# A change to a kernel

A Trainium2 kernel in raw Bass. Each change is traced through the code before it is run; then its result is given, and at the end why.

## The inputs

From the reference program:

~~~python
kernel_name = 'mk_adj_preln_d2_adj_r2_819f32'
~~~

The reference program's inputs, by name, type and shape:

~~~text
x: float32 [3327, 256]
adj: float32 [3327, 3327]
L0_gnn_W1: float32 [256, 64]
L0_gnn_W2: float32 [64, 64]
L0_gnn_W3: float32 [256, 64]
L0_gnn_U1: float32 [2, 256, 256]
L0_gnn_U2: float32 [2, 256, 256]
L0_gnn_U3: float32 [2, 256, 256]
L0_gnn_gamma: float32 [256]
L0_gnn_beta: float32 [256]
L1_gnn_weight: float32 [256, 256]
L1_gnn_bias: float32 [256]
L1_gnn_node_w: float32 [256, 1]
L1_gnn_edge_w: float32 [256, 256]
~~~

## The kernel

This version passes the check below. Parts that the changes do not touch are left out, as marked.

~~~python
from contextlib import ExitStack
import numpy as np
import concourse.bass as bass
from concourse import mybir
ALU = mybir.AluOpType
ACT = mybir.ActivationFunctionType
F32 = mybir.dt.float32
F16 = mybir.dt.float16
BF16 = mybir.dt.bfloat16
I8 = mybir.dt.int8
AX = mybir.AxisListType
P = 128
N = 3327
NT = -(-N // P)
NPAD = NT * P
D = 256
DA = 64
KC = D // P
HALF = NT // 2
CH = 512
NCH = -(-N // CH)
# ... lines 22 to 33 left out
LAST = TRIPLES - 1
# ... lines 35 to 38 left out
PIECES = (0, 7, 14, 20, 26)
NPIECE = len(PIECES) - 1
class Own:
    def __init__(self, eng, sem):
        self.eng, self.sem, self.base, self.n = eng, sem, 0, 0
    def start(self, base):
        self.base, self.n = base, 0
    def link(self, ins):
        self.n += 1
        ins.then_inc(self.sem, 1)
        self.eng.wait_ge(self.sem, self.base + self.n)
# ... lines 50 to 53 left out
def program(nc, x, adjT, adjR, W1T, W2, W3, U1, U2, U3, gamma, beta, weight, bias, edge_w, ident_in, out):
    with ExitStack() as ctx:
# ... lines 56 to 60 left out
        sc_d = scratch("sc_d", (NT, NCH - 1, P, CH))
        xb_d = scratch("xb_d", (P, NT, D))
        x1_d = scratch("x1_d", (P, NT, D))
        psum = [ctx.enter_context(nc.psum_tensor(f"bank{b}", [P, CH], F32)) for b in range(8)]
        def sb_in(stack):
            return lambda name, shape, dt: stack.enter_context(nc.sbuf_tensor(name, shape, dt))
        def sem_in(stack):
            held = []
            def sem(name):
                held.append(stack.enter_context(nc.semaphore(name)))
                return held[-1]
# ... lines 72 to 75 left out
                        for s in held:
                            pool.sem_clear(s)
            return sem, cleared
        sb = sb_in(ctx)
        ident = sb("ident", [P, P], F32)
        rinv = sb("rinv", [P, NT], F32)
        cinv = sb("cinv", [P, NT], F32)
        csum = sb("csum", [P, NT], F32)
# ... lines 84 to 95 stand in the diff
            held = ctx.enter_context(ExitStack())
            def kept(name, shape):
                return held.enter_context(nc.sbuf_tensor(name, shape, F32, side="right"))
            xab = kept("xab", [P, NT, D])
            last_row = kept("last_row", [P, NPAD])
            last_wT = kept("last_wT", [P, 2, CH])
            last_xa = kept("last_xa", [P, 2, D])
            last_rk = kept("last_rk", [P, 6])
            with ExitStack() as s1:
                sbs = sb_in(s1)
                x2 = sbs("x2", [P, NT, 2 * D], F32)
                layer_step(nc, sem_in, psum, sb_in, 1, later, x2, xab, locals())
        with ExitStack() as l1:
            sb1 = sb_in(l1)
            hth = sb1("hth", [P, KC, NPAD], F16)
            htl = sb1("htl", [P, KC, NPAD], F16)
            sup = sb1("sup", [P, NT, 2 * D], F16)
            natt_in = sb1("natt_in", [P, NT], F32)
            adj = sb1("e_adj", [P, 3, NPAD], F32)
            adj_in = [l1.enter_context(nc.semaphore(f"e_adj_in{i}")) for i in range(3)]
            phase_mid(nc, sem_in, psum, sb_in, locals())
            held.close()
            phase_edges(nc, sem_in, psum, sb_in, locals())
# ... lines 119 to 125 stand in the diff
    with ExitStack() as c:
        sb = sb_in(c)
        sem, cleared = sem_in(c)
# ... lines 129 to 134 stand in the diff
        mv = sb("h_mv", [P, NT, 2], F32)
        ve, inv, cor, nmr, power = (sb("h_" + n, [P, NT], F32) for n in ("ve", "inv", "cor", "nmr", "power"))
        x_in = [sem(f"h_x_in{i}") for i in range(NB)]
        S = {n: sem("h_" + n) for n in (
            "ident_in", "w12_in", "wk_in", "own_dve", "own_pool", "moments", "roots_ready", "consts", "h_ready", "w12_done", "w12_ready",
            "xt_done", "xt_ready", "qk_done", "k_high", "q_high", "qk_low", "q_kept")}
        c.callback(cleared)
        block = c.enter_context(nc.Block())
        @block.sync
        def _(sp):
            def load(i):
                tiles = slice(BATCH[i], BATCH[i + 1])
                sp.dma_start(xs[:, tiles, :], x[:, tiles, :]).then_inc(x_in[i], 16)
            load(0)
            load(1)
            sp.dma_start(ident[:], ident_in).then_inc(S["ident_in"], 16)
            sp.dma_start(w1t[:], W1T).then_inc(S["w12_in"], 16)
            sp.dma_start(w2[:], W2).then_inc(S["w12_in"], 16)
# ... lines 153 to 158 stand in the diff
        def _(pool):
            own = Own(pool, S["own_pool"])
            def inverse_roots(i):
                k = slice(BATCH[i], BATCH[i + 1])
                pool.wait_ge(S["moments"], BATCH[i + 1])
                r, v, w = inv[:, k], ve[:, k], cor[:, k]
                own.link(nc.gpsimd.tensor_scalar(v, mv[:, k, 1], EPS, None, ALU.add))
# ... lines 166 to 173 left out
            def keep(t):
                pool.wait_ge(S["q_high"], t + 1)
                nc.gpsimd.tensor_copy(qs[0:DA, t * P:(t + 1) * P], q16[0:DA, t % 4, :]).then_inc(S["q_kept"], 1)
# ... lines 177 to 184 left out
        def _(dve):
# ... lines 186 to 192 left out
            def low_parts(t):
                cols = slice(t * P, (t + 1) * P)
                dve.wait_ge(S["k_high"], t + 1)
                dve.wait_ge(S["q_high"], t + 1)
                nc.vector.tensor_tensor(kl2[:, cols], psK[t % 4][:, 0:P], kh2[:, cols], ALU.subtract)
                nc.vector.tensor_tensor(qs[DA:P, cols], psK[t % 4][DA:P, P:2 * P], q16[DA:P, t % 4, :], ALU.subtract).then_inc(S["qk_low"], 1)
# ... lines 199 to 208 left out
        def _(act):
# ... lines 210 to 213 left out
            def columns(t):
                act.wait_ge(S["xt_done"], t + 1)
                if t >= 2:
                    act.wait_ge(S["qk_done"], t - 1)
                nc.scalar.activation(xT[:, t % 2], psX[t % 3][:, 0:D].rearrange("p (c n) -> p c n", c=KC), ACT.Copy).then_inc(S["xt_ready"], 1)
            def high_parts(t):
                act.wait_ge(S["qk_done"], t + 1)
                nc.scalar.activation(kh2[:, t * P:(t + 1) * P], psK[t % 4][:, 0:P], ACT.Copy).then_inc(S["k_high"], 1)
                if t >= 4:
                    act.wait_ge(S["qk_low"], t - 3)
# ... lines 224 to 232 stand in the diff
                if 1 <= t <= NT:
                    columns(t - 1)
                if t >= 3:
                    high_parts(t - 3)
        @block.tensor
        def _(pe):
            def turn(t):
# ... lines 240 to 242 left out
                for k in range(KC):
                    last = nc.tensor.transpose(psX[t % 3][:, k * P:(k + 1) * P], hb[:, t, k * P:(k + 1) * P], ident[:])
                last.then_inc(S["xt_done"], 1)
            def project(t):
                pe.wait_ge(S["xt_ready"], t + 1)
                if t >= 4:
                    pe.wait_ge(S["qk_low"], t - 3)
                for n, w in enumerate((wk2, wq2)):
                    for k in range(KC):
                        last = nc.tensor.matmul(psK[t % 4][:, n * P:(n + 1) * P], w[:, k, :], xT[:, t % 2, k, :], start=(k == 0), stop=(k == KC - 1))
                last.then_inc(S["qk_done"], 1)
            pe.wait_ge(S["w12_in"], 32)
            for k in range(KC):
                last = nc.tensor.matmul(psW[:, k * DA:(k + 1) * DA], w1t[:, k * P:(k + 1) * P], w2[:], start=True, stop=True)
            last.then_inc(S["w12_done"], 1)
            pe.wait_ge(S["ident_in"], 16)
            for t in range(NT + 2):
# ... lines 260 to 267 stand in the diff
    def before(x):
        return min(max(x - start, 0), stop - start) * count // (stop - start)
    return range(before(b), before(b + 1))
def roles(g):
    return [r for r in (0, 1, 2) if 3 * g + r < NT]
def load_order(g):
    return [r for r in ((1, 0) if g == LAST else (2, 0, 1)) if r in roles(g)]
def home(g, r):
# ... lines 276 to 281 left out
def layer_step(nc, sem_in, psum, sb_in, s, qk, s_op, a_op, env):
    qs, kh2, kl2 = qk
    adjT, adjR, ident, csum, rinv, cinv = (env[n] for n in ("adjT", "adjR", "ident", "csum", "rinv", "cinv"))
    sxT_d, su_d, zu_d = (env[n] for n in ("sxT_d", "su_d", "zu_d"))
    U1, U2, U3 = env["U1"], env["U2"], env["U3"]
    SW = D * (s + 1)
    SN = SW + (1 - s)
    SX = NT if s == 0 else 0
    tag = f"s{s}_"
    NSLAB = 2 if s else 3
    RSX, RXA = (1, 2) if s else (6, 3)
# ... lines 293 to 295 left out
    DONE = [(g, r) for g in range(TRIPLES) for r in roles(g)]
    USES = []
    ITEMS = ("turn", "su", "zu", "qk") if s == 0 else ()
    for g in range(LAST):
        USES += [("quad", NGRP * (3 * g + r) + q) for r in roles(g) for q in range(NGRP)]
        USES += [(kind, 3 * g + r) for r in roles(g) for kind in ITEMS]
    for r in roles(LAST):
        USES += [("quad", NGRP * (3 * LAST + r) + q) for q in range(NGRP)]
        USES += [(kind, 3 * LAST + r) for kind in ITEMS]
    PLACE = {use: v for v, use in enumerate(USES)}
# ... lines 306 to 314 left out
    def attends_out(g, b):
        quads = NGRP * len(roles(g - 1)) if g else 0
        return [3 * (g - 1) + n // NGRP for n in due(b, 3, 3 + quads, quads) if n % NGRP == NGRP - 1] if g else []
    with ExitStack() as c:
        sb = sb_in(c)
        sem, cleared = sem_in(c)
        rows = [env["last_row"] if s == 1 and h == home(LAST, 1) else sb(f"{tag}rows{h}", [P, NPAD], F32) for h in range(6)]
# ... lines 322 to 324 left out
        wT = env["last_wT"] if s else sb(tag + "wT", [P, 2, CH], F32)
        sx_out = sb(tag + "sx_out", [P, RSX, SW], F32)
        xa_out = env["last_xa"] if s else sb(tag + "xa_out", [P, RXA, D], F32)
        mx = sb(tag + "mx", [P, 6, NCH], F32)
        nb, Z, target, mid, hit, mass, kept = (
            sb(tag + n, [P, 6], F32) for n in ("nb", "Z", "target", "mid", "hit", "mass", "kept"))
        rk = env["last_rk"] if s else sb(tag + "rk", [P, 6], F32)
        cnt, gap, over, sgn, fac, mean = (sb(tag + n, [P, 1], F32) for n in ("cnt", "gap", "over", "sgn", "fac", "mean"))
        u12 = sb(tag + "u12", [P, KC, 2 * D], F32)
        S = {n: sem(tag + n) for n in (
            "lg_done", "lg_free", "nb_ready", "exp_done", "w_ready", "rk_ready", "tr_done", "ev_done", "ax_done",
            "acc_free", "slab_used", "sa_free", "rows_zero", "a_eval", "a_begun", "a_over", "a_sgn", "a_fac", "a_mid",
            "weights")}
        if s == 0:
            strip = sb("strip", [P, 2, 7 * P], F32)
            strip_in = [sem(f"strip_in{i}") for i in range(2)]
            parts = sb("parts", [P, NT, 1 + NT], F32)
            u3 = sb("s0_u3", [P, KC, 2 * D], F32)
# ... lines 343 to 355 stand in the diff
            x2_in = [sem(f"s1_x2_in{i}") for i in range(NPIECE)]
            S.update({n: sem(tag + n) for n in (
                "xab_in", "c_own", "cinv_ready", "x2_ready", "xb_laid", "xb_added", "front_added", "back_added")})
            xa_added = [sem(f"{tag}xa_added{i}") for i in range(2)]
        slab_in = [sem(f"{tag}slab_in{i}") for i in range(NSLAB)]
        mass_done = [sem(f"{tag}mass{r}") for r in range(2)]
        begun, mid_ready, hit_ready = ([sem(f"{tag}{n}{r}") for r in range(2)] for n in ("begun", "mid", "hit"))
# ... lines 363 to 365 left out
        def row(g, r):
            return rows[home(g, r)][:, 0:N]
        def wide_row(g, r):
            return rows[home(g, r)][:]
        def rest(g, r):
            return rows[home(g, r)][:, N:NPAD]
        def w2d(ap):
# ... lines 373 to 378 stand in the diff
        def _(sp):
            def strips(i):
                t, p = divmod(i, NPIECE)
                n = PIECES[p + 1] - PIECES[p]
                if i >= NSLAB:
                    sp.wait_ge(S["slab_used"], i - NSLAB + 1)
                sp.dma_start(slab[:, i % NSLAB, 0:n, :], adjT[t, :, PIECES[p]:PIECES[p + 1], :]).then_inc(slab_in[i % NSLAB], 16)
                if s == 0:
                    if i >= 2:
                        sp.wait_ge(S["slab_used"], i - 1)
                    sp.dma_start(strip[:, i % 2, 0:n * P], adjR[t, :, PIECES[p] * P:PIECES[p + 1] * P]).then_inc(strip_in[i % 2], 16)
                elif p == 0:
                    if t >= 2:
                        sp.wait_ge(S["slab_used"], NPIECE * (t - 1))
                    sp.dma_start(xT[:, t % 2], sxT_d[t]).then_inc(xt_in[t % 2], 16)
            if s == 1:
                for n in ("xt_stored", "su_stored", "zu_stored"):
                    sp.wait_ge(env["kept_in"][n], 16 * NT)
                for p in range(NPIECE):
                    tiles = slice(PIECES[p], PIECES[p + 1])
                    sp.dma_start(s_op[:, tiles, :], su_d[tiles].rearrange("t p d -> p t d")).then_inc(x2_in[p], 16)
            for i in range(NSLAB):
                strips(i)
            sp.dma_start(u12[:, :, 0:D], w2d(U1[1 - s])).then_inc(S["weights"], 16)
            sp.dma_start(u12[:, :, D:2 * D], w2d(U2[1 - s])).then_inc(S["weights"], 16)
            if s == 0:
                for k in range(2):
                    sp.dma_start(u3[:, :, k * D:(k + 1) * D], w2d(U3[k])).then_inc(S["weights"], 16)
            else:
# ... lines 408 to 413 stand in the diff
                pool.wait_ge(S["sa_free"], 2 * t + 2)
                pool.dma_start(zu_d[t, :, 0:D], sx_out[:, 0, 0:D], accum_op=ALU.add).then_inc(S["front_added"], 16)
                pool.wait_ge(S["front_added"], 16 * (t + 1))
                pool.dma_start(zu_d[t, :, 0:D], sx_out[:, 0, D:2 * D], accum_op=ALU.add).then_inc(S["back_added"], 16)
            def add_attended(f):
                pool.wait_ge(S["acc_free"], f + 1)
# ... lines 420 to 428 stand in the diff
                pool.dma_start(env["xb_d"], env["beta"].unsqueeze(1).to_broadcast([P, NT, D]), accum_op=ALU.add).then_inc(S["xb_added"], 16)
                pool.wait_ge(env["kept_in"]["zu_stored"], 16 * NT)
                for g in range(TRIPLES):
                    for b in range(2 * BISECT):
                        for n in attends_out(g, b):
                            add_attended(n)
                        for t in SWEPT.get((g, b), []):
# ... lines 436 to 442 left out
        def _(act):
# ... lines 444 to 448 left out
            def begin(g, r):
                act.wait_ge(S["exp_done"], LOADS.index((g, r)) + 1)
                nc.scalar.activation(st(target, g, 2), st(Z, g, r), ACT.Copy, scale=2.0 * P_NUC - 1.0).then_inc(S["a_begun"], 1)
                nc.scalar.activation(st(mid, g, 2), st(Z, g, r), ACT.Copy, scale=-LEAST * 2.0 ** LOG_STEP).then_inc(S["a_begun"], 1)
                act.wait_ge(S["a_begun"], 2 * (g + 1))
            def sides(g, it):
                up, down = rate(it)
                last = -1.0 if it + 1 == BISECT else 1.0
                nc.scalar.activation(fac[:], st(mid, g, 2), ACT.Copy, scale=last * (down - up) / 2).then_inc(S["a_fac"], 1)
                nc.scalar.activation(mean[:], st(mid, g, 2), ACT.Copy, scale=last * (down + up) / 2).then_inc(S["a_fac"], 1)
# ... lines 459 to 469 left out
            def evacuate(n):
# ... lines 471 to 474 left out
                nc.scalar.activation(wT[:, n % 2, 0:w], bank_of("quad", n)[:, 0:w], ACT.Copy).then_inc(S["ev_done"], 1)
            def attended(f):
# ... lines 477 to 482 left out
                nc.scalar.activation(xa_out[:, f % RXA], psA[f % 2][:, 0:D], ACT.Copy, scale=rk[:, f % 6:f % 6 + 1]).then_inc(S["acc_free"], 1)
            def swept(t):
# ... lines 485 to 490 left out
                if s == 0:
                    nc.scalar.activation(parts[:, t, :], psS[t % 2][:, D:SN + NT], ACT.Copy).then_inc(S["col_done"], 1)
                    nc.scalar.activation(sx_out[:, t % RSX], psS[t % 2][:, 0:SW], ACT.Copy).then_inc(S["sa_free"], 1)
                else:
                    act.wait_ge(S["cinv_ready"], 1)
                    for k, rate_of in enumerate((rinv, cinv)):
                        nc.scalar.activation(sx_out[:, 0, k * D:(k + 1) * D], psS[t % 2][:, k * D:(k + 1) * D], ACT.Copy,
                                             scale=rate_of[:, t:t + 1]).then_inc(S["sa_free"], 1)
            def columns(t):
                act.wait_ge(S["turned"], t + 1)
                if t >= 1:
                    act.wait_ge(S["qk_done"], t)
                    act.wait_ge(S["xt_stored"], 16 * t)
                nc.scalar.activation(xT[:], bank_of("turn", t).rearrange("p (c n) -> p c n", n=P), ACT.Copy).then_inc(S["xt_ready"], 1)
            def send_columns(t):
                act.wait_ge(S["xt_ready"], t + 1)
                act.dma_start(sxT_d[t], flat(xT[:, 0:KC, :])).then_inc(S["xt_stored"], 16)
            def mixed(t):
                act.wait_ge(S["su_done"], t + 1)
                act.wait_ge(S["rinv_ready"], t // 3 + 1)
                if t >= 1:
                    act.wait_ge(S["su_stored"], 16 * t)
                nc.scalar.activation(su_out[:, 0:D], bank_of("su", t)[:, 0:D], ACT.Copy, scale=rinv[:, t:t + 1]).then_inc(S["su_taken"], 1)
                nc.scalar.activation(su_out[:, D:2 * D], bank_of("su", t)[:, D:2 * D], ACT.Copy).then_inc(S["su_taken"], 1)
            def send_mixed(t):
                act.wait_ge(S["su_taken"], 2 * (t + 1))
                act.dma_start(su_d[t], su_out[:]).then_inc(S["su_stored"], 16)
            def mixed_attended(t):
                act.wait_ge(S["zu_done"], t + 1)
                if t >= 1:
                    act.wait_ge(S["zu_stored"], 16 * t)
                nc.scalar.activation(zu_out[:], bank_of("zu", t)[:], ACT.Copy).then_inc(S["zu_taken"], 1)
            def send_attended(t):
                act.wait_ge(S["zu_taken"], t + 1)
# ... lines 525 to 535 stand in the diff
                if after == 2:
                    send_columns(t)
                if after == 3:
                    mixed(t)
                if after == 4:
                    send_mixed(t)
                    mixed_attended(t)
                if after == 5:
# ... lines 544 to 549 left out
            def fill(g, b):
                if g >= 1:
                    quads = NGRP * len(roles(g - 1))
# ... lines 553 to 558 left out
                if s == 0 and g >= 1:
                    for r in roles(g - 1):
                        item(3 * (g - 1) + r, b - TURN - STRIDE * r)
                if g + 1 < TRIPLES:
                    when = (20, 29, 37)[-len(roles(g + 1)):]
# ... lines 564 to 593 left out
            for r in roles(LAST)[:2 - s]:
# ... lines 595 to 597 left out
        def _(dve):
            def take(n):
                l, ch = divmod(n, NCH)
                g, r = LOADS[l]
                w = chunk_width(ch)
                if ch == 0 and g >= 2:
                    old = next(q for q in roles(g - 2) if home(g - 2, q) == home(g, r))
# ... lines 605 to 608 left out
            def highest(l):
                g, r = LOADS[l]
                dve.wait_ge(S["lg_free"], NCH * (l + 1))
# ... lines 612 to 680 left out
                nc.vector.reciprocal(rk[:, f % 6:f % 6 + 1], kept[:, f % 6:f % 6 + 1]).then_inc(S["rk_ready"], 1)
            def row_sums(g):
                n = len(roles(g))
                dve.wait_ge(S["col_done"], 3 * g + n)
                nc.vector.tensor_scalar(parts[:, 3 * g:3 * g + n, 0], parts[:, 3 * g:3 * g + n, 0], 1e-12, None, ALU.max).then_inc(S["rsum_ready"], 1)
            def row_rates(g):
                n = len(roles(g))
# ... lines 688 to 698 stand in the diff
                nc.vector.tensor_scalar(csum[:], csum[:], 1e-12, None, ALU.max).then_inc(S["c_own"], 1)
                dve.wait_ge(S["c_own"], 2)
                nc.vector.reciprocal(cinv[:], csum[:]).then_inc(S["cinv_ready"], 1)
            def scale_operand(p):
                n = PIECES[p + 1] - PIECES[p]
                dve.wait_ge(S["cinv_ready"], 1)
                dve.wait_ge(x2_in[p], 16)
# ... lines 706 to 708 left out
            if s == 1:
                for n in ("xt_stored", "su_stored", "zu_stored"):
                    dve.wait_ge(env["kept_in"][n], 16 * NT)
# ... lines 712 to 715 left out
            for n in range(3 * NCH):
                take(n)
                if n % NCH == NCH - 1:
                    highest(n // NCH)
            def between(g, b):
                if g >= 1 and b == 2:
                    cut(g - 1, 2)
                if g >= 1 and b == 3:
                    for q in roles(g - 1):
                        scale(3 * (g - 1) + q)
                if s == 0 and g >= 1:
# ... lines 727 to 730 left out
                    for q in roles(g - 1):
# ... lines 732 to 737 left out
                if g + 1 < TRIPLES:
                    loads = len(roles(g + 1))
                    start = 35 - 9 * loads
                    for n in due(b - 1, start, 35, NCH * loads):
                        if n % NCH == NCH - 1:
                            highest(3 * (g + 1) + n // NCH)
                    for n in due(b, start, 35, NCH * loads):
                        take(3 * NCH * (g + 1) + n)
# ... lines 746 to 760 left out
            for e in range(2 * BISECT - FIRST_PART):
# ... lines 762 to 765 left out
                if e == 2:
                    cut(LAST - 1, 2)
                    for q in roles(LAST - 1):
# ... lines 769 to 787 left out
            if s == 0:
                low_parts(3 * LAST + 1)
        @block.tensor
        def _(pe):
            def logits(n):
                l, ch = divmod(n, NCH)
                g, r = LOADS[l]
                t = 3 * g + r
# ... lines 796 to 801 stand in the diff
                nc.tensor.matmul(psL[n % 2][:, 0:w], lhs, kl2[:, cols], start=False, stop=True).then_inc(S["lg_done"], 1)
            def sweep(i, half):
                t, p = divmod(i, NPIECE)
                middle = (PIECES[p] + PIECES[p + 1]) // 2
                blocks = range(middle, PIECES[p + 1]) if half else range(PIECES[p], middle)
                acc = psS[t % 2][:, 0:SN]
                whole = psS[t % 2][:, 0:SN + SX]
                if s == 1 and t == 0:
                    pe.wait_ge(S["x2_ready"], p + 1)
                if p == 0 and half == 0:
# ... lines 812 to 814 left out
                    if s == 1:
# ... lines 816 to 818 left out
                        for k in range(KC):
                            nc.tensor.matmul(acc, xT[:, t % 2, k * P:(k + 1) * P], u12[:, k, :], start=False, stop=False)
                pe.wait_ge(slab_in[i % NSLAB], 16 * (i // NSLAB + 1))
                for j in blocks:
                    ins = nc.tensor.matmul(acc, slab[:, i % NSLAB, j - PIECES[p], :], s_op[:, j, 0:SN], start=False, stop=(j == NT - 1))
                if s == 0:
                    pe.wait_ge(strip_in[i % 2], 16 * (i // 2 + 1))
                    for j in blocks:
                        k = j - PIECES[p]
                        ins = nc.tensor.matmul(psS[t % 2][:, SN + j:SN + j + 1], strip[:, i % 2, k * P:(k + 1) * P], s_op[:, 0, D:SN],
                                               start=False, stop=(j == NT - 1), skip_group_check=True)
                if half:
                    ins.then_inc(S["slab_used"], 1)
            def claim(kind, i):
                v = PLACE[kind, i]
                if v >= 2:
                    old, j = USES[v - 2]
                    if old == "quad":
                        pe.wait_ge(S["ev_done"], j + 1)
                    if old == "turn":
                        pe.wait_ge(S["xt_ready"], j + 1)
                    if old == "su":
                        pe.wait_ge(S["su_taken"], 2 * (j + 1))
# ... lines 842 to 848 stand in the diff
                g, r = DONE[f]
                if q == 0:
                    pe.wait_ge(S["w_ready"], f + 1)
                bank = claim("quad", n)
                for k, j in enumerate(group_blocks(q)):
                    ins = nc.tensor.transpose(bank[:, k * P:(k + 1) * P], rows[home(g, r)][:, j * P:(j + 1) * P], ident[:])
                ins.then_inc(S["tr_done"], 1)
            def attend(n):
# ... lines 857 to 862 left out
                for k, j in enumerate(group_blocks(q)):
                    ins = nc.tensor.matmul(psA[f % 2][:, 0:D], wT[:, n % 2, k * P:(k + 1) * P], a_op[:, j, 0:D],
                                           start=(j == 0), stop=(j == NT - 1))
                ins.then_inc(S["ax_done"], 1)
            def turn(t):
                pe.wait_ge(S["sa_free"], t + 1)
                pe.wait_ge(S["acc_free"], t + 1)
                bank = claim("turn", t)
                for k in range(KC):
                    nc.tensor.transpose(bank[:, k * P:(k + 1) * P], sx_out[:, t % RSX, k * P:(k + 1) * P], ident[:])
                for k in range(KC):
                    ins = nc.tensor.transpose(bank[:, (KC + k) * P:(KC + k + 1) * P], xa_out[:, t % RXA, k * P:(k + 1) * P], ident[:])
                ins.then_inc(S["turned"], 1)
            def mix_swept(t):
# ... lines 877 to 879 left out
                bank = claim("su", t)
                for k in range(KC):
                    ins = nc.tensor.matmul(bank[:], xT[:, k, :], u12[:, k, :], start=(k == 0), stop=(k == KC - 1))
                ins.then_inc(S["su_done"], 1)
            def mix_attended(t):
                bank = claim("zu", t)
                nc.tensor.matmul(bank[:], xT[:, KC, :], u3[:, 0, :], start=True, stop=False)
                nc.tensor.matmul(bank[:, 0:D], ident[:], s_op[:, t, 0:D], start=False, stop=False, skip_group_check=True)
# ... lines 888 to 896 stand in the diff
                logits(n)
            def item(t, after):
                if after == 0:
                    turn(t)
                if after == 2:
                    mix_swept(t)
                if after == 3:
# ... lines 904 to 906 left out
            for g in range(TRIPLES):
                for b in range(BEATS):
                    if g + 1 < TRIPLES:
                        loads = len(roles(g + 1))
                        for n in due(b, 34 - 9 * loads, 34, NCH * loads):
                            logits(3 * NCH * (g + 1) + n)
                    if g >= 1:
                        first = 3 * NGRP * (g - 1)
                        quads = NGRP * len(roles(g - 1))
# ... lines 916 to 919 left out
                        if s == 0:
                            for r in roles(g - 1):
# ... lines 922 to 924 left out
            for r in roles(LAST)[:2 - s]:
# ... lines 926 to 935 left out
def phase_mid(nc, sem_in, psum, sb_in, env):
    ident, zu_d, xb_d, x1_d = env["ident"], env["zu_d"], env["xb_d"], env["x1_d"]
    hth, htl, sup, natt_in = (env[n] for n in ("hth", "htl", "sup", "natt_in"))
# ... lines 939 to 942 left out
    psT, psE, psW = psum[0:2], psum[2:4], psum[4:8]
    PAIR = 2 * P
    xab, last_row, last_wT, last_xa, last_rk = (env[n] for n in ("xab", "last_row", "last_wT", "last_xa", "last_rk"))
# ... lines 946 to 949 left out
    with ExitStack() as c:
        sb = sb_in(c)
        sem, cleared = sem_in(c)
        wt = sb("m_wt", [P, KC, D + 1], F32)
        ew = sb("m_ew", [P, KC, D], F32)
# ... lines 955 to 958 left out
        hT = sb("m_hT", [P, 2, KC, PAIR], F32)
# ... lines 960 to 963 left out
        t_in = [sem(f"m_tin{i}") for i in range(RING)]
        x1_stored = [sem(f"m_x1_stored{i}") for i in range(6)]
        S = {n: sem("m_" + n) for n in (
# ... lines 967 to 970 left out
        block = c.enter_context(nc.Block())
        @block.sync
        def _(sp):
            def w2d(ap):
                return ap.rearrange("(c p) n -> p c n", p=P)
            def load(t):
                u = t % RING
                if t == NT - 1:
                    sp.wait_ge(S["last_added"], 16)
                sp.dma_start(tin[:, u, 0, :], zu_d[t, :, 0:D]).then_inc(t_in[u], 16)
                sp.dma_start(tin[:, u, 1, :], xb_d[:, t, :]).then_inc(t_in[u], 16)
            load(0)
            load(1)
            sp.dma_start(gam[:], env["gamma"]).then_inc(S["norm_in"], 16)
            for t in range(2, RING):
                load(t)
            sp.dma_start(ew[:], w2d(env["edge_w"])).then_inc(S["weights"], 16)
            sp.dma_start(wt[:], w2d(env["weight"])).then_inc(S["weights"], 16)
            for t in range(NT):
                sp.wait_ge(S["x1_ready"], t + 1)
                sp.dma_start(x1_d[:, t, :], x1[:, t % 6]).then_inc(x1_stored[t % 6], 16)
                if t + RING < NT:
                    load(t + RING)
                if t in (6, 10, 14):
                    k = (t - 6) // 4
                    sp.dma_start(env["adj"][:, k], env["adjR"][k]).then_inc(env["adj_in"][k], 16)
            for u in range(6):
                sp.wait_ge(x1_stored[u], 16 * len(range(u, NT, 6)))
# ... lines 999 to 1027 left out
        def _(dve):
            done = 0
            def moments(i, w, of):
                nonlocal done
                for k in range(2):
                    nc.vector.bn_stats(stat[:, w + k], of[k]).then_inc(S["measured"], 1)
                for k in range(2):
                    done += 1
                    dve.wait_ge(S["measured"], done)
# ... lines 1037 to 1045 left out
            def normalize(j):
                cell = j % CELLS
                dve.wait_ge(S["roots_ready"], j + 1)
                for k in range(2):
                    y = tin[:, (2 * j + k) % RING, 0]
                    nc.vector.scalar_tensor_tensor(out=y, in0=y, scalar=mv[:, cell, k, 0:1], in1=gam[:],
                                                   op0=ALU.subtract, op1=ALU.mult).then_inc(S["centred"], 1)
# ... lines 1053 to 1063 left out
            def low_parts(i):
                cols = slice(2 * i * P, 2 * i * P + PAIR)
                dve.wait_ge(S["edge_high"], i + 1)
                nc.vector.tensor_tensor(htl[:, :, cols], psE[i % 2][:].rearrange("p (c n) -> p c n", c=KC), hth[:, :, cols],
                                        ALU.subtract).then_inc(S["edge_taken"], 1)
                for t in (2 * i, 2 * i + 1):
                    dve.wait_ge(S["node_high"], t + 1)
                    nc.vector.tensor_tensor(sup[:, t, D:2 * D], psW[t % 4][:, 0:D], sup[:, t, 0:D], ALU.subtract)
                    nc.vector.tensor_copy(natt_in[:, t:t + 1], psW[t % 4][:, D:D + 1]).then_inc(S["node_taken"], 1)
# ... lines 1073 to 1082 left out
        def _(act):
# ... lines 1084 to 1091 left out
            def columns(i):
# ... lines 1093 to 1095 left out
                nc.scalar.activation(hT[:, i % 2], psT[i % 2][:].rearrange("p (c n) -> p c n", c=KC), ACT.Copy).then_inc(S["ht_ready"], 1)
            def high_parts(i):
                cols = slice(2 * i * P, 2 * i * P + PAIR)
                act.wait_ge(S["edge_done"], i + 1)
                nc.scalar.activation(hth[:, :, cols], psE[i % 2][:].rearrange("p (c n) -> p c n", c=KC), ACT.Copy).then_inc(S["edge_high"], 1)
                for t in (2 * i, 2 * i + 1):
                    act.wait_ge(S["node_done"], t + 1)
                    nc.scalar.activation(sup[:, t, 0:D], psW[t % 4][:, 0:D], ACT.Copy).then_inc(S["node_high"], 1)
            for q in range(NGRP):
# ... lines 1105 to 1108 left out
                nc.scalar.activation(last_wT[:, q % 2, 0:w], psL[q % 2][:, 0:w], ACT.Copy).then_inc(S["last_kept"], 1)
            act.wait_ge(S["last_summed"], NGRP)
            nc.scalar.activation(last_xa[:, 1], psA[:, 0:D], ACT.Copy, scale=last_rk[:, (NT - 1) % 6:(NT - 1) % 6 + 1]).then_inc(S["last_scaled"], 1)
# ... lines 1112 to 1124 left out
        def _(pe):
            def turn(i):
                if i >= 2:
                    pe.wait_ge(S["ht_ready"], i - 1)
                for t in (2 * i, 2 * i + 1):
                    pe.wait_ge(S["h2_ready"], t + 1)
                    for k in range(KC):
# ... lines 1132 to 1134 left out
            def project(i):
# ... lines 1136 to 1140 left out
                for d in range(KC):
                    for k in range(KC):
                        last = nc.tensor.matmul(psE[i % 2][:, d * PAIR:(d + 1) * PAIR], ew[:, k, d * P:(d + 1) * P], hT[:, i % 2, k, :],
                                                start=(k == 0), stop=(k == KC - 1))
                last.then_inc(S["edge_done"], 1)
                for t in (2 * i, 2 * i + 1):
                    if t >= 4:
                        pe.wait_ge(S["node_taken"], t - 3)
                    rows = slice((t % 2) * P, (t % 2) * P + P)
                    for k in range(KC):
                        last = nc.tensor.matmul(psW[t % 4][:, 0:D + 1], hT[:, i % 2, k, rows], wt[:, k, :], start=(k == 0), stop=(k == KC - 1))
                    last.then_inc(S["node_done"], 1)
            def last_blocks(q):
                if q >= 2:
                    pe.wait_ge(S["last_kept"], q - 1)
                for k, j in enumerate(group_blocks(q)):
                    last = nc.tensor.transpose(psL[q % 2][:, k * P:(k + 1) * P], last_row[:, j * P:(j + 1) * P], ident[:])
                last.then_inc(S["last_turned"], 1)
            def last_sums(q):
                pe.wait_ge(S["last_kept"], q + 1)
                for k, j in enumerate(group_blocks(q)):
# ... lines 1162 to 1177 left out
KEPT = [(t, ch) for t in range(NT) for ch in range(own_chunk(t) + 1, NCH)]
MIRRORED = [(t, ch) for t in range(NT) for ch in range(own_chunk(t))]
def phase_edges(nc, sem_in, psum, sb_in, env):
    ident, adjR, x1_d, out = env["ident"], env["adjR"], env["x1_d"], env["out"]
    hth, htl, sup, natt_in = (env[n] for n in ("hth", "htl", "sup", "natt_in"))
    adj, adj_in = env["adj"], env["adj_in"]
# ... lines 1184 to 1186 left out
    HALF = 4
    PEN = (0, 2 * CH, 4 * CH, N)
    STAGES = 4
    SLOTS = 6
    sc_d = env["sc_d"]
    with ExitStack() as c:
        sb = sb_in(c)
        sem, cleared = sem_in(c)
        stage = sb("e_stage", [P, STAGES, CH], F32)
        ring = sb("e_ring", [P, SLOTS, CH], F32)
        em = sb("e_rows", [P, 3, NPAD], F32)
        pen = sb("e_pen", [P, 2, NPAD], BF16)
        wh = sb("e_wh", [P, 4, CH], F16)
        wl = sb("e_wl", [P, 4, CH], F16)
# ... lines 1201 to 1208 left out
        na = {n: sem("e_node_" + n) for n in ("cut", "top", "all_top", "shift", "exps", "total", "inverse", "done")}
        S = {n: sem("e_" + n) for n in (
            "bias_in", "lg_done", "lg_free", "nb_ready", "exp_done", "w_ready", "tr_done", "hi_done", "lo_done",
            "ax_done", "fac_ready", "xr_ready", "out_ready", "zero", "pen_ready", "kept", "top_ready")}
        ring_in = [sem(f"e_ring_in{i}") for i in range(SLOTS)]
        put = [sem(f"e_put{i}") for i in range(STAGES)]
        xr_in, stored = ([sem(f"e_{n}{i}") for i in range(2)] for n in ("xr_in", "stored"))
        c.callback(cleared)
        block = c.enter_context(nc.Block())
        @block.sync
        def _(sp):
            for t in range(2):
                sp.dma_start(xr[:, t], x1_d[:, t, :]).then_inc(xr_in[t], 16)
            sp.dma_start(bias[:], env["bias"]).then_inc(S["bias_in"], 16)
            def put_aside(t, ch):
                i = KEPT.index((t, ch))
                blocks = range(ch * CH // P, min(NT, (ch + 1) * CH // P))
                cols = slice(t * P % CH, t * P % CH + P)
                sp.wait_ge(S["kept"], i + 1)
                sp.dma_start(sc_d[blocks[0]:blocks[-1] + 1, own_chunk(t), :, cols].rearrange("b p j -> p b j"),
                             stage[:, i % STAGES, 0:P * len(blocks)].rearrange("p (b j) -> p b j", j=P)).then_inc(put[i % STAGES], 16)
            def fetch(t, ch):
                m = MIRRORED.index((t, ch))
                for k in range(CH // P):
                    i = KEPT.index((ch * CH // P + k, own_chunk(t)))
                    sp.wait_ge(put[i % STAGES], 16 * (i // STAGES + 1))
                if m >= SLOTS:
                    t0, ch0 = MIRRORED[m - SLOTS]
                    sp.wait_ge(S["lg_done"], NCH * t0 + ch0 + 1)
                sp.dma_start(ring[:, m % SLOTS], sc_d[t, ch]).then_inc(ring_in[m % SLOTS], 16)
            for t in range(NT):
                for q in range(NCH):
                    if (t, q) in KEPT:
                        put_aside(t, q)
                    for ch in range(NCH):
                        if (t + 1, ch) in MIRRORED and min(ch + 2, NCH - 1) == q:
# ... lines 1245 to 1263 left out
        def _(act):
# ... lines 1265 to 1273 left out
            def keep(t, ch):
                i, n = KEPT.index((t, ch)), NCH * t + ch
# ... lines 1276 to 1279 left out
                nc.scalar.activation(stage[:, i % STAGES, 0:w], psL[n % 2][:, 0:w], ACT.Copy).then_inc(S["kept"], 1)
# ... lines 1281 to 1284 left out
            for ch in range(1, NCH):
# ... lines 1286 to 1292 left out
            for ch in range(EARLY, NCH):
                keep(1, ch)
            for t in range(NT):
                for q in range(NGRP):
# ... lines 1297 to 1301 left out
                    nc.scalar.activation(wh[:, n % 4, 0:w], psT[n % 4][:, 0:w], ACT.Copy).then_inc(S["hi_done"], 1)
# ... lines 1303 to 1314 left out
        def _(dve):
            def penalty(t, part):
                cols = slice(PEN[part], PEN[part + 1])
                dve.wait_ge(adj_in[t % 3], 16 * (t // 3 + 1))
                if t >= 2:
                    dve.wait_ge(S["lg_free"], NCH * (t - 1))
                nc.vector.tensor_scalar(pen[:, t % 2, cols], adj[:, t % 3, cols], 0.0, NEG_BIG, ALU.is_le, ALU.mult).then_inc(S["pen_ready"], 1)
            def take(t, ch):
                n = NCH * t + ch
# ... lines 1324 to 1331 left out
                cols = slice(ch * CH, ch * CH + w)
                nc.vector.tensor_tensor(em[:, t % 3, cols], psL[n % 2][:, 0:w], pen[:, t % 2, cols], ALU.add).then_inc(S["lg_free"], 1)
            def top(t, part):
                cols = slice(HALF * CH, N) if part else slice(0, HALF * CH)
                dve.wait_ge(S["lg_free"], NCH * t + (NCH if part else HALF))
                nc.vector.tensor_reduce(mx[:, t % 2, part:part + 1], em[:, t % 3, cols], AX.X, ALU.max).then_inc(S["top_ready"], 1)
# ... lines 1338 to 1340 left out
            def take_on(t, ch):
# ... lines 1342 to 1344 left out
                if ch == NCH - 1:
# ... lines 1346 to 1365 left out
            for ch in range(NCH):
# ... lines 1367 to 1369 left out
            for ch in range(NCH):
# ... lines 1371 to 1376 left out
            for t in range(NT):
                if t == 1:
# ... lines 1379 to 1381 left out
                    nc.vector.tensor_scalar(natt[:], natt[:], col[:, 5:6], None, ALU.mult).then_inc(na["done"], 1)
                    dve.wait_ge(na["done"], 1)
                for q in range(NGRP):
# ... lines 1385 to 1387 left out
                    nc.vector.tensor_tensor(wl[:, n % 4, 0:w], psT[n % 4][:, 0:w], wh[:, n % 4, 0:w], ALU.subtract).then_inc(S["lo_done"], 1)
# ... lines 1389 to 1396 left out
        def _(pe):
            def mirror(t, ch):
                n, m = NCH * t + ch, MIRRORED.index((t, ch))
                pe.wait_ge(S["lg_free"], n - 1)
                pe.wait_ge(ring_in[m % SLOTS], 16 * (m // SLOTS + 1))
                for k in range(CH // P):
                    blk = slice(k * P, (k + 1) * P)
                    ins = nc.tensor.transpose(psL[n % 2][:, blk], ring[:, m % SLOTS, blk], ident[:])
                ins.then_inc(S["lg_done"], 1)
            def scores(t, ch):
                n = NCH * t + ch
                w = min(CH, NPAD - ch * CH)
                rows, cols = slice(t * P, (t + 1) * P), slice(ch * CH, ch * CH + w)
                if n >= 2:
                    pe.wait_ge(S["lg_free"], n - 1)
                bank = psL[n % 2][:, 0:w]
                for i, (lhs, rhs) in enumerate(((hth, hth), (hth, htl), (htl, hth))):
                    for k in range(KC):
                        ins = nc.tensor.matmul(bank, lhs[:, k, rows], rhs[:, k, cols], start=(i + k == 0), stop=(i + k == 3))
                ins.then_inc(S["lg_done"], 1)
            def transposes(t, q):
# ... lines 1418 to 1422 left out
                for k, j in enumerate(group_blocks(q)):
                    ins = nc.tensor.transpose(psT[n % 4][:, k * P:(k + 1) * P], em[:, t % 3, j * P:(j + 1) * P], ident[:])
                ins.then_inc(S["tr_done"], 1)
            def attend(t, q):
# ... lines 1427 to 1431 left out
                for k, j in enumerate(group_blocks(q)):
                    blk = slice(k * P, (k + 1) * P)
                    nc.tensor.matmul(acc, wh[:, n % 4, blk], sup[:, j, 0:D], start=(j == 0), stop=False)
                    nc.tensor.matmul(acc, wh[:, n % 4, blk], sup[:, j, D:2 * D], start=False, stop=False)
                    ins = nc.tensor.matmul(acc, wl[:, n % 4, blk], sup[:, j, 0:D], start=False, stop=(j == NT - 1))
                ins.then_inc(S["ax_done"], 1)
            pe.wait_ge(S["zero"], 1)
            for t in range(AHEAD):
                for ch in range(NCH):
# ... lines 1441 to 1452 left out
def kernel(**inputs):
# ... lines 1454 to 1462 left out
    arrays = {
# ... lines 1464 to 1467 left out
        "W2": a["L0_gnn_W2"], "W3": a["L0_gnn_W3"],
# ... lines 1469 to 1481 left out
~~~

## The check

Each version is built for the chip and then run in the instruction-level simulator with its race detector on. The run must end, and the outputs must be finite and agree with the reference within bounds. A version can fail by a data race, a semaphore race, a deadlock, NaN or inf, wrong values, a read of memory that it has not written, or a refusal by the build. The simulator fills memory that was never written with NaN and refuses most reads of bytes that still belong to an earlier tile.

## Change 1, to the kernel above

~~~diff
--- before.py
+++ after.py
@@ -84,12 +84,11 @@
         with ExitStack() as l0:
             sb0 = sb_in(l0)
             later = [sb0(n, [P, NPAD], F16) for n in ("qs1", "kh1", "kl1")]
-            kept_in = {n: l0.enter_context(nc.semaphore("s0_" + n)) for n in ("xt_stored", "su_stored", "zu_stored")}
+            kept_in = {n: l0.enter_context(nc.semaphore("s0_" + n)) for n in ("xt_stored", "su_stored", "zu_stored", "kq_spread0", "kq_spread1", "kq_last")}
             with ExitStack() as s0:
                 sbs = sb_in(s0)
                 qs, kh2, kl2 = (sbs(n, [P, NPAD], F16) for n in ("qs0", "kh0", "kl0"))
-                wq2 = sbs("wq2", [P, KC, P], F32)
-                wk2 = sbs("wk2", [P, KC, P], F32)
+                wkq = sbs("wkq", [P, KC, P], F32)
                 hb = sbs("hb", [P, NT, HROW], F32)
                 phase_h(nc, sem_in, psum, sb_in, locals())
                 layer_step(nc, sem_in, psum, sb_in, 0, (qs, kh2, kl2), hb, hb, locals())
@@ -119,7 +118,7 @@
 def phase_h(nc, sem_in, psum, sb_in, env):
     x, W1T, W2, W3, ident_in = env["x"], env["W1T"], env["W2"], env["W3"], env["ident_in"]
     ident, hb = env["ident"], env["hb"]
-    qs, kh2, kl2, wq2, wk2 = (env[n] for n in ("qs", "kh2", "kl2", "wq2", "wk2"))
+    qs, kh2, kl2, wkq = (env[n] for n in ("qs", "kh2", "kl2", "wkq"))
     BATCH = (0, 2, 6, 10, 14, 18, 22, 26)
     NB = len(BATCH) - 1
     psW, psX, psK = psum[0], psum[1:4], psum[4:8]
@@ -129,6 +128,8 @@
         xs = sb("xs", [P, NT, D], F32)
         xT = sb("xT", [P, 2, KC, P], F32)
         q16 = sb("q16", [P, 4, P], F16)
+        wq2 = sb("wq2", [P, KC, P], F32)
+        wk2 = sb("wk2", [P, KC, P], F32)
         w1t = sb("w1t", [DA, D], F32)
         w2 = sb("w2", [DA, DA], F32)
         stat = sb("h_stat", [P, NT, 6], F32)
@@ -153,6 +154,7 @@
             for half in range(2):
                 sp.dma_start(wk2[:, :, half * DA:(half + 1) * DA],
                              W3.rearrange("(c p) n -> p c n", p=P)).then_inc(S["wk_in"], 16)
+            sp.dma_start(wkq[:, :, 0:DA], W3.rearrange("(c p) n -> p c n", p=P)).then_inc(S["wk_in"], 16)
             for i in range(2, NB):
                 load(i)
         @block.gpsimd
@@ -224,9 +226,8 @@
                     act.wait_ge(S["q_kept"], t - 3)
                 nc.scalar.activation(q16[:, t % 4, :], psK[t % 4][:, P:2 * P], ACT.Copy).then_inc(S["q_high"], 1)
             act.wait_ge(S["w12_done"], 1)
-            for half in range(2):
-                nc.scalar.activation(wq2[:, :, half * DA:(half + 1) * DA],
-                                     psW[:, 0:KC * DA].rearrange("p (c n) -> p c n", c=KC), ACT.Copy).then_inc(S["w12_ready"], 1)
+            for half in (wq2[:, :, 0:DA], wq2[:, :, DA:P], wkq[:, :, DA:P]):
+                nc.scalar.activation(half, psW[:, 0:KC * DA].rearrange("p (c n) -> p c n", c=KC), ACT.Copy).then_inc(S["w12_ready"], 1)
             for t in range(NT + 3):
                 if t < NT:
                     positive(t)
@@ -260,8 +261,8 @@
                 if t < NT:
                     turn(t)
                 if t == 2:
-                    pe.wait_ge(S["wk_in"], 32)
-                    pe.wait_ge(S["w12_ready"], 2)
+                    pe.wait_ge(S["wk_in"], 48)
+                    pe.wait_ge(S["w12_ready"], 3)
                 if t >= 2:
                     project(t - 2)
 def due(b, start, stop, count):
@@ -343,13 +344,14 @@
             xT = sb("s0_xT", [P, 2 * KC, P], F32)
             su_out = sb("s0_su_out", [P, 2 * D], F32)
             zu_out = sb("s0_zu_out", [P, 2 * D], F32)
-            q16 = sb("s0_q16", [P, P], F16)
+            kq16 = sb("s0_kq16", [P, 2, 2, P], F16)
             S.update(env["kept_in"])
-            wq2, wk2 = env["wq2"], env["wk2"]
+            wkq = env["wkq"]
+            kq_spread = [S["kq_spread0"], S["kq_spread1"]]
             qs1, kh1, kl1 = env["later"]
             S.update({n: sem(tag + n) for n in (
                 "col_done", "csum_done", "rsum_ready", "rinv_ready", "turned", "xt_ready", "su_done", "su_taken",
-                "zu_done", "zu_taken", "qk_done", "k_high", "q_high", "qk_low", "q_kept")})
+                "zu_done", "zu_taken", "qk_done", "kq_high", "kq_low")})
         else:
             xT = sb("s1_xT", [P, 2, D], F32)
             xt_in = [sem(f"s1_xt_in{i}") for i in range(2)]
@@ -373,6 +375,16 @@
             return ap.rearrange("(c p) n -> p c n", p=P)
         def bank_of(kind, i):
             return psT[PLACE[kind, i] % 2]
+        def spread_high(queue, t, done):
+            cols = slice(t * P, (t + 1) * P)
+            queue.wait_ge(S["kq_high"], t + 1)
+            for to, rows_of in ((kh1[0:DA, cols], slice(0, DA)), (kh1[DA:P, cols], slice(0, DA)), (qs1[0:DA, cols], slice(DA, P))):
+                queue.dma_start(to, kq16[rows_of, t % 2, 0, :]).then_inc(done, 16)
+        def spread_low(queue, t, done):
+            cols = slice(t * P, (t + 1) * P)
+            queue.wait_ge(S["kq_low"], t + 1)
+            for to, rows_of in ((kl1[0:DA, cols], slice(0, DA)), (kl1[DA:P, cols], slice(0, DA)), (qs1[DA:P, cols], slice(DA, P))):
+                queue.dma_start(to, kq16[rows_of, t % 2, 1, :]).then_inc(done, 16)
         c.callback(cleared)
         block = c.enter_context(nc.Block())
         @block.sync
@@ -408,6 +420,10 @@
                 sp.dma_start(a_op[:], zu_d[:, :, D:2 * D].rearrange("t p d -> p t d")).then_inc(S["xab_in"], 16)
             for i in range(NSLAB, NPIECE * NT):
                 strips(i)
+            if s == 0:
+                for t in range(3 * LAST, NT):
+                    spread_high(sp, t, S["kq_last"])
+                    spread_low(sp, t, S["kq_last"])
         @block.gpsimd
         def _(pool):
             def add_swept(t):
@@ -420,9 +436,9 @@
                 pool.wait_ge(S["back_added"], 16 * (f + 1))
                 pool.dma_start(zu_d[f, :, 0:D], xa_out[:, f % 2], accum_op=ALU.add).then_inc(xa_added[f % 2], 16)
             if s == 0:
-                for t in range(NT):
-                    pool.wait_ge(S["q_high"], t + 1)
-                    nc.gpsimd.tensor_copy(qs1[0:DA, t * P:(t + 1) * P], q16[0:DA, :]).then_inc(S["q_kept"], 1)
+                for t in range(3 * LAST):
+                    spread_high(pool, t, kq_spread[t % 2])
+                    spread_low(pool, t, kq_spread[t % 2])
             else:
                 pool.dma_start(env["xb_d"], env["x"]).then_inc(S["xb_laid"], 16)
                 pool.wait_ge(S["xb_laid"], 16)
@@ -525,11 +541,9 @@
                 act.dma_start(zu_d[t], zu_out[:]).then_inc(S["zu_stored"], 16)
             def high_parts(t):
                 act.wait_ge(S["qk_done"], t + 1)
-                nc.scalar.activation(kh1[:, t * P:(t + 1) * P], bank_of("qk", t)[:, 0:P], ACT.Copy).then_inc(S["k_high"], 1)
-                if t >= 1:
-                    act.wait_ge(S["qk_low"], t)
-                    act.wait_ge(S["q_kept"], t)
-                nc.scalar.activation(q16[:], bank_of("qk", t)[:, P:2 * P], ACT.Copy).then_inc(S["q_high"], 1)
+                if t >= 2:
+                    act.wait_ge(kq_spread[t % 2], 96 * (t // 2))
+                nc.scalar.activation(kq16[:, t % 2, 0, :], bank_of("qk", t)[:, 0:P], ACT.Copy).then_inc(S["kq_high"], 1)
             def item(t, after):
                 if after == 1:
                     columns(t)
@@ -688,11 +702,8 @@
                 dve.wait_ge(S["rsum_ready"], g + 1)
                 nc.vector.reciprocal(rinv[:, 3 * g:3 * g + n], parts[:, 3 * g:3 * g + n, 0]).then_inc(S["rinv_ready"], 1)
             def low_parts(t):
-                cols = slice(t * P, (t + 1) * P)
-                dve.wait_ge(S["k_high"], t + 1)
-                dve.wait_ge(S["q_high"], t + 1)
-                nc.vector.tensor_tensor(kl1[:, cols], bank_of("qk", t)[:, 0:P], kh1[:, cols], ALU.subtract)
-                nc.vector.tensor_tensor(qs1[DA:P, cols], bank_of("qk", t)[DA:P, P:2 * P], q16[DA:P, :], ALU.subtract).then_inc(S["qk_low"], 1)
+                dve.wait_ge(S["kq_high"], t + 1)
+                nc.vector.tensor_tensor(kq16[:, t % 2, 1, :], bank_of("qk", t)[:, 0:P], kq16[:, t % 2, 0, :], ALU.subtract).then_inc(S["kq_low"], 1)
             def column_rates():
                 nc.vector.tensor_scalar(csum[:], csum[:], 1.0, None, ALU.add).then_inc(S["c_own"], 1)
                 dve.wait_ge(S["c_own"], 1)
@@ -796,6 +807,10 @@
                 w = chunk_width(ch)
                 if n >= 2:
                     pe.wait_ge(S["lg_free"], n - 1)
+                if s == 1 and n == NCH - 1:
+                    for u in range(2):
+                        pe.wait_ge(env["kept_in"][f"kq_spread{u}"], 96 * (3 * LAST // 2))
+                    pe.wait_ge(env["kept_in"]["kq_last"], 96 * len(roles(LAST)))
                 cols = slice(ch * CH, ch * CH + w)
                 lhs = qs[:, t * P:(t + 1) * P]
                 nc.tensor.matmul(psL[n % 2][:, 0:w], lhs, kh2[:, cols], start=True, stop=False)
@@ -842,7 +857,7 @@
                     if old == "zu":
                         pe.wait_ge(S["zu_taken"], j + 1)
                     if old == "qk":
-                        pe.wait_ge(S["qk_low"], j + 1)
+                        pe.wait_ge(S["kq_low"], j + 1)
                 return psT[v % 2]
             def transposes(n):
                 f, q = divmod(n, NGRP)
@@ -888,9 +903,8 @@
                 nc.tensor.matmul(bank[:], xT[:, KC + 1, :], u3[:, 1, :], start=False, stop=True).then_inc(S["zu_done"], 1)
             def project(t):
                 bank = claim("qk", t)
-                for n, w in enumerate((wk2, wq2)):
-                    for k in range(KC):
-                        ins = nc.tensor.matmul(bank[:, n * P:(n + 1) * P], w[:, k, :], xT[:, KC + k, :], start=(k == 0), stop=(k == KC - 1))
+                for k in range(KC):
+                    ins = nc.tensor.matmul(bank[:, 0:P], wkq[:, k, :], xT[:, KC + k, :], start=(k == 0), stop=(k == KC - 1))
                 ins.then_inc(S["qk_done"], 1)
             pe.wait_ge(S["rows_zero"], 6)
             for n in range(3 * NCH):
~~~

### Trace

1. The diff, in order.
 - `kept_in` gains `kq_spread0`, `kq_spread1` and `kq_last`. `wq2` and `wk2` move into `phase_h`, and `wkq` [128, 2, 128] F32 takes their outer place.
 - `phase_h`: a third W3 load goes into `wkq[:, :, 0:DA]`, a third ACT copy into `wkq[:, :, DA:P]`, and the PE thresholds become 48 and 3.
 - `layer_step` 0: `q16` becomes `kq16` [128, 2, 2, 128] F16, and five semaphores become `kq_high` and `kq_low`.
 - `spread_high` and `spread_low`: six DMAs per tile from `kq16` to `kh1`, `kl1` and `qs1`. SP issues them for tiles 24 and 25, Pool for tiles 0 to 23.
 - ACT `high_parts`, DVE `low_parts`, PE `claim` and `project` are rewritten. Layer 1's `logits` waits for the spreads at n = 6.

2. Is `wkq` wholly written before use? `wk_in` collects three DMAs of 16, and PE waits for 48. The ACT loop over three halves gives `w12_ready` 3, and PE waits for 3. DMA and ACT write disjoint columns. PE itself made both waits, so its reads in `layer_step` follow them. `wq2` and `wk2` now live only inside `phase_h`, where their last readers are.

3. Is the mathematics the same? Formerly `bank[:, 0:P]` held k in both partition halves and `bank[:, P:2P]` held q in both. Now `wkq` as stationary operand gives k on partitions 0-63 and q on 64-127.
 - `kh1` takes high rows 0-63 twice and `qs1[0:DA]` takes high rows 64-127.
 - `kl1` takes low rows 0-63 twice and `qs1[DA:P]` takes low rows 64-127.
 Every former destination gets its former content. The dtypes are F16 on both sides, so the plain DMAs cast nothing and are allowed on SP. The DVE subtraction has one PSUM input and one SBUF input, with SBUF output.

4. Ring of two in `kq16`. At t = 0 and 1 ACT has no wait. At t = 2 it waits for `kq_spread0` >= 96, which is six DMAs of 16 for tile 0. At t = 13 it waits for `kq_spread1` >= 576, tiles 1, 3, ..., 11. At t = 24 it waits for 1152 on parity 0 (tiles 0 to 22, twelve of them), and at t = 25 for 1152 on parity 1. Could a later tile's increments fill the count? Tile t's spread begins after `kq_high` t+1, which follows ACT's wait, so only the counted DMAs are outstanding. DVE's low write follows `kq_high`, hence the same wait. The ring and its counts are exact.

5. PSUM and progress. `claim` on an old qk bank waits for `kq_low` j+1. DVE reads after ACT through `kq_high`, and the increment comes with the last read. Pool has no other work in layer 0, so its waits on ACT and DVE close no cycle. SP issues all 104 strips before its waits for `kq_high` 25 and 26.

6. Does layer 1 read spreads too early? `logits` n = 0 to 5 reads `kh2` columns 0 to 3071, tiles 0 to 23, before the new wait. NCH = 7 and the wait stands at n = 6, whose columns 3072 to 3326 lie in tiles 24 and 25. In layer 0, ACT's `high_parts(24)` and `high_parts(25)` already waited for 1152 on both parities, and the phase boundary carries that to PE. At n = 6, `kq_last` >= 192 equals 2 x 96. The destination reads are covered.

7. The other end of those last DMAs is their source. `spread_high(sp, t, S["kq_last"])` and `spread_low` read `kq16` for tiles 24 and 25. `kq16` belongs to layer 0's inner stack and is freed when `layer_step` 0 returns. Nothing in the printed layer 0 waits for `kq_last`; its only wait is PE's at n = 6 in layer 1. Are these bytes reused before that?

8. Addresses, per partition, from the printed shapes, with the left-out slab taken as 3 x 7 x 128 F32, `dump` as 3328 BF16, `adump` as 3327 I8 and `HROW` as 283. Outer: about 824 bytes plus `later` 19968, so about 20.8 K. Layer 0: qs, kh, kl 19968; `wkq` 1024; `hb` about 29432; rows 79872; `dump` 6656; `adump` 3327; slab 10752; `wT` 4096; `sx_out` 6144; `xa_out` 3072; small tiles about 400; `u12` 4096; `strip` 7168; `parts` 2808; `u3` 4096; `xT`, `su_out`, `zu_out` 2048 each. `kq16` then starts near byte 210000.
 Layer 1 takes `xab` first from the right side: 26 x 256 x 4 = 26624 bytes. With about 208 KiB usable (212992) it covers about 186368 to 212992. `kq16` lies inside it, by more than 1 KB on either side. A shift of the whole usable range moves both alike. Lines 322-324 are left out, so the sum is an estimate.

9. Who writes `xab` first? SP in layer 1: `sp.dma_start(a_op[:], zu_d[:, :, D:2 * D]...)`. Before it, SP waits for `xt_stored`, `su_stored` and `zu_stored` at 416, then issues `x2` loads, two unblocked strips and the `u12` loads. None of those waits names `kq_last`. The three old semaphores covered the old DMA-read sources `xT`, `su_out` and `zu_out`; the former `q16` was read only by engines. `kq16` is a new DMA-read source without such a wait.

10. Could another chain order them? `zu_stored` for tile 25 comes from an ACT-issued DMA of `zu_out`, before the qk item, and says nothing of the spreads. PE's wait at n = 6 signals SP only through later work, while the `a_op` load needs none of it. The block's end sees the spreads issued, and the existence of `kept_in` shows that DMAs may outlive the block. Both the spreads and the `a_op` load sit on SP's queue. The Trainium skill's DMA page gives only a per-ring promise about earlier reads and states that nothing orders DMAs across the 16 engines; the completion semaphore is the ordering. The 64-row source and the 128-row destination divide partitions among engines differently, so the ring promise does not cover all bytes.

11. Weighing: arithmetic, counts, the `wkq` load and PSUM use hold. The fault that stands is the write of `xab` over `kq16` while the last spreads may still be reading it, with no semaphore between them. The estimate of addresses rests on some left-out lines, and a checker that treats one queue as ordered would let it go. The forecast is a data race at the start of layer 1.

Verdict before the run: it fails with a data race (chance of passing: 40 in 100).

### Result

The version failed with a data race.

~~~text
RaceCondition: Single-core race (core 0)
WRITE(xab) without proper synchronization with prior op READ(s0_kq16) that updates s0_kq_last to 32, but this WRITE only waited on s0_kq_last >= 0. Both are SDMA packets (numbered per (queue, engine) ring, over the whole run, in the order their producers registered them): prior is packets on HWDGE queue of SP (qSPDynamicHW) engines 0,1,2,3,4,5,6,7,8,9,10,11,12,13,14,15 (#226 on engine 0); current is packets on HWDGE queue of SP (qSPDynamicHW) engines 0,1,2,3,4,5,6,7,8,9,10,11,12,13,14,15 (#246 on engine 0): the two DMAs spray these bytes over their engines differently (or the simulator does no [cut]
Prior Instruction I-1475 :  SP DMACopy out=[dt.float16@kh1_set+216064:[[3328, 64], [1, 128]]] in=[dt.float16@s0_kq16_set:[[512, 64], [1, 128]]] queue=qSPDynamicHW mode=Copy oob_is_err=True cce_op=AluOpType.bypass single_packet=False ant_dge_precooked=False  update:S[s0_kq_last]+=16
Current Instruction I-13024 :  SP DMACopy out=[dt.float32@xab_set:[[6656, 128], [256, 26], [1, 256]]] in=[dt.float32@zu_d_set+256:[[512, 128], [65536, 26], [1, 256]]] queue=qSPDynamicHW mode=Copy oob_is_err=True cce_op=AluOpType.bypass single_packet=False ant_dge_precooked=True  update:S[s1_xab_in]+=16
~~~

## Trying a fix

Step 9 found this fault. `I-1475` reads `s0_kq16` into `kh1` at 216064 = 64 x 3328 + 3072, the second DMA of `spread_high(sp, 24, S["kq_last"])`, hence 32. `I-13024` is the `a_op` load into `xab`. SP must first wait for all 192.

~~~diff
--- before.py
+++ after.py
@@ -418,4 +418,5 @@
                     sp.dma_start(u3[:, :, k * D:(k + 1) * D], w2d(U3[k])).then_inc(S["weights"], 16)
             else:
+                sp.wait_ge(env["kept_in"]["kq_last"], 96 * len(roles(LAST)))
                 sp.dma_start(a_op[:], zu_d[:, :, D:2 * D].rearrange("t p d -> p t d")).then_inc(S["xab_in"], 16)
             for i in range(NSLAB, NPIECE * NT):
~~~

Tiles 24 and 25 issue six DMAs of 16 each, so 192 is the full count and every read of `kq16` precedes the load. All twelve were issued on SP in layer 0, so the wait cannot deadlock. `kq_spread0` and `kq_spread1` were awaited in full by ACT. The remaining risks are a different overlap through left-out allocations, or a fault around the three added kept semaphores that the first message hid. Chance of passing: 85 in 100.

The patched version passed the check.

The run confirms that SP's wait for 192 before the `a_op` load cures the reported race; the patched version was not run on a chip. It leaves the spreads free to overlap SP's `x2`, first strip and `u12` loads of layer 1. It gives up only their overlap with the `a_op` load and what SP issues behind it. The same wait after SP's last `spread_low` in layer 0 is another place for it.

## Why change 1 failed

The rule that decides is the one on the Trainium skill's DMA page: only the full completion count shows that a DMA has ended. The order within one ring does not reach across the 16 engines, over which the packets of one queue are spread. Before the change `q16` was read by engines alone, so no DMA could still be reading it after layer 0. A chip has the same unordered pair, and a late read would put bytes of `xab` into `kh1`; how often was not measured.

The trace in hindsight. Steps 7 to 10 decided it. The result settles the overlap that step 8 inferred; the exact addresses stay an estimate, since they rest on left-out slab lines and a guessed `HROW`. It also settles step 11's doubt whether one queue counts as ordered: the message names one queue and says that the two DMAs spray these bytes over their engines differently. The patched version's pass bears out that the missing wait on `kq_last` was the whole fault that the check could see.

Step 1 is false in "five semaphores become `kq_high` and `kq_low`": four go (`k_high`, `q_high`, `qk_low`, `q_kept`), and `qk_done` stays.

Step 5's "Pool has no other work in layer 0" and step 10's placing of `zu_stored` before the qk item rest partly on left-out lines. The counts 96, 576, 1152, 416 and 192 hold.

To carry over. When a change makes a scratch tile the source of DMAs, check that their full completion count is awaited before anything writes the tile's bytes again, which may be in the next phase once its stack has closed. One case that needs no such wait is a later DMA write whose packets follow the earlier reads of the same bytes in the same ring, that is, on one queue of one engine. A wait on an engine other than the one that issues that write does not by itself order it, and neither does the same issuing queue.
